# A change to a kernel

A Trainium2 kernel in Tile. Each change is traced through the code before it is run; then its result is given, and at the end why.

## The inputs

The reference program's inputs, by name, type and shape:

~~~text
x: float32 [16, 1024, 128]
adj: float32 [16, 1024, 1024]
nodemask: int32 [16, 1024]
L0_gnn_Wv: float32 [128, 128]
L0_gnn_bv: float32 [128]
L0_gnn_Wk: float32 [128, 128]
L0_gnn_bk: float32 [128]
L0_gnn_Wq: float32 [128, 128]
L0_gnn_bq: float32 [128]
L0_gnn_Wo: float32 [128, 128]
L0_gnn_bo: float32 [128]
L1_gnn_Wr1: float32 [128, 128]
L1_gnn_Wx1: float32 [128, 128]
L1_gnn_b1: float32 [128]
L1_gnn_g1: float32 [128]
L1_gnn_be1: float32 [128]
L1_gnn_Wr2: float32 [128, 128]
L1_gnn_Wx2: float32 [128, 128]
L1_gnn_b2: float32 [128]
L1_gnn_g2: float32 [128]
L1_gnn_be2: float32 [128]
L1_gnn_Wr3: float32 [128, 128]
L1_gnn_Wx3: float32 [128, 128]
L1_gnn_b3: float32 [128]
L1_gnn_g3: float32 [128]
L1_gnn_be3: float32 [128]
L1_gnn_Wl: float32 [384, 128]
L1_gnn_bl: float32 [128]
~~~

## The kernel

This version passes the check below. Parts that the changes do not touch are left out, as marked.

~~~python
from contextlib import ExitStack
import concourse.bass as bass
import concourse.tile as tile
from concourse import mybir
# ... lines 5 to 10 stand in the diff
AX = mybir.AxisListType
P = 128
B, N, D = 16, 1024, 128
NB = N // P
# ... lines 15 to 32 stand in the diff
    consts = ctx.enter_context(tc.tile_pool(name="consts", bufs=1))
    dram = ctx.enter_context(tc.tile_pool(name="dram", bufs=1, space=bass.MemoryType.DRAM))
    x2_d = [dram.tile([P, NB, D], F32, name=f"x2_d{b}") for b in range(B)]
    keep_d = [dram.tile([NB, B, P, P], BF, name=f"keep_d{s}") for s in range(NB)]
    adjT_d = [[dram.tile([P, NB, 512], F32, name=f"adjT_d{b}_{h}") for h in range(2)] for b in range(B)]
    jp = consts.tile([P, P], I32, name="jp")
    nc.gpsimd.iota(jp, pattern=[[1, P]], base=0, channel_multiplier=-1)
    identf = consts.tile([P, P], F32, name="identf")
    nc.vector.tensor_scalar(identf, jp, 0.0, None, op0=OP.is_equal)
    identb = consts.tile([P, P], BF, name="identb")
    nc.vector.tensor_scalar(identb, jp, 0.0, None, op0=OP.is_equal)
    ones = consts.tile([P, P], F32, name="ones")
    nc.vector.memset(ones, 1.0)
    eps = consts.tile([P, 1], F32, name="eps")
    nc.vector.memset(eps, EPS)
    def load_const(name, shape, src):
        t = consts.tile(shape, F32, name=name)
        nc.sync.dma_start(t, src)
        return t
    def column(name):
        return load_const("c_" + name, [P, 1], a[name].rearrange("(p o) -> p o", o=1))
    def row_all(name):
        ap = a[name]
        return load_const("r_" + name, [P, P], bass.AP(tensor=ap.tensor, offset=ap.offset, ap=[[0, P], [1, P]]))
    wq, wk, wv, wo = (load_const("w_" + n, [P, P], a[n]) for n in ("L0_gnn_Wq", "L0_gnn_Wk", "L0_gnn_Wv", "L0_gnn_Wo"))
    bq, bk = column("L0_gnn_bq"), column("L0_gnn_bk")
    bv = load_const("bv", [1, P], a["L0_gnn_bv"].rearrange("(o p) -> o p", o=1))
    bo = row_all("L0_gnn_bo")
    wr = [load_const(f"wr{k}", [P, P], a[f"L1_gnn_Wr{k}"]) for k in (1, 2, 3)]
    wx = [load_const(f"wx{k}", [P, P], a[f"L1_gnn_Wx{k}"]) for k in (1, 2, 3)]
    bs = [column(f"L1_gnn_b{k}") for k in (1, 2, 3)]
    gs = [column(f"L1_gnn_g{k}") for k in (1, 2, 3)]
    bes = [column(f"L1_gnn_be{k}") for k in (1, 2, 3)]
    wl = load_const("wl", [P, 3, P], a["L1_gnn_Wl"].rearrange("(k p) e -> p k e", p=P))
    bl = row_all("L1_gnn_bl")
    mfc = consts.tile([P, B * NB], F32, name="mfc")
    def layernorm_T(xt, hn, hT, small, psum, tag):
        st = small.tile([P, NB, nc.vector.BN_STATS_DIM], F32, name="ln_st")
        mv = small.tile([P, NB, 2], F32, name="ln_mv")
        sd = small.tile([P, NB], F32, name="ln_sd")
        for k in range(NB):
            nc.vector.bn_stats(st[:, k, :], xt[:, k, :])
            nc.vector.bn_aggr(mv[:, k, :], st[:, k, :])
            if k % 4 == 3:
                yield
        nc.scalar.activation(sd, mv[:, :, 1], AF.Sqrt, bias=eps)
        yield
        rs = small.tile([P, NB], F32, name="ln_rs")
        nc.vector.reciprocal(rs, sd)
        for k in range(NB):
            nc.vector.tensor_scalar(hn[:, k, :], xt[:, k, :], mv[:, k, 0:1], rs[:, k:k + 1],
                                    op0=OP.subtract, op1=OP.mult)
            if k % 4 == 3:
                yield
        for g in range(2):
            pt = psum.tile([P, 4, P], F32, name=tag)
            for k in range(4):
                nc.tensor.transpose(pt[:, k, :], hn[:, 4 * g + k, :], identf)
            yield
            nc.scalar.activation(hT[:, 512 * g:512 * g + 512], pt.rearrange("p a b -> p (a b)"), AF.Relu)
        yield
    with ExitStack() as s1:
        dil = s1.enter_context(tc.tile_pool(name="dil", bufs=1))
        dsm = s1.enter_context(tc.tile_pool(name="dsm", bufs=2))
        att = s1.enter_context(tc.tile_pool(name="att", bufs=2))
        dps = s1.enter_context(tc.tile_pool(name="dps", bufs=1, space=bass.MemoryType.PSUM))
        aps = s1.enter_context(tc.tile_pool(name="aps", bufs=2, space=bass.MemoryType.PSUM))
        zero = dil.tile([P, P], BF, name="zero")
        nc.vector.memset(zero, 0.0)
        same = dil.tile([P, B], F32, name="same")
        nc.vector.tensor_reduce(same, identf.rearrange("p (s b) -> p b s", b=B), axis=AX.X, op=OP.add)
        num_w = dil.tile([P, P], BF, name="num_w")
        nc.vector.tensor_scalar(num_w.rearrange("p (s b) -> p s b", b=B),
                                same[:, None, :].to_broadcast([P, NB, B]), U, None, op0=OP.mult)
        off_w = dil.tile([P, P], BF, name="off_w")
        nc.vector.scalar_tensor_tensor(off_w, jp, 0.0, num_w, op0=OP.is_gt, op1=OP.mult)
        seg = dil.tile([P, NB], F32, name="seg")
        nc.vector.tensor_reduce(seg, identf.rearrange("p (s b) -> p s b", b=B), axis=AX.X, op=OP.add)
        thr = dil.tile([P, NB], F32, name="thr")
        nc.vector.tensor_scalar(thr, seg, -1.5, 2.0, op0=OP.mult, op1=OP.add)
        qn = dil.tile([P, N], F32, name="qn")
        nmi = att.tile([P, N], I32, name="nmi", tag="hn", bufs=1)
        for s in range(NB):
            nc.sync.dma_start(nmi[16 * s:16 * s + 16, :], nodemask)
        nc.vector.tensor_scalar(qn, nmi, 0.0, 2048.0 * U2, op0=OP.is_equal, op1=OP.mult)
        nc.vector.tensor_scalar(qn, qn, HALF_Q * U2, None, op0=OP.add)
        nmr = att.tile([P, P], I32, name="nmr", tag="oT")
        nc.sync.dma_start(nmr, nodemask.rearrange("b (k i) -> (b k) i", i=P))
        nmf = att.tile([P, P], F32, name="nmf", tag="o")
        nc.vector.tensor_copy(nmf, nmr)
        pt = aps.tile([P, P], F32, name="pm")
        nc.tensor.transpose(pt, nmf, identf)
        nc.vector.tensor_copy(mfc, pt)
        W = {}
        def load_rows(I, c):
            if c == 0:
                W[I] = dil.tile([P, P, P], BF, name="W", bufs=2)
            stg = dil.tile([P, 8, P], F32, name="stg", bufs=3)
            for s in range(NB):
                nc.sync.dma_start(stg[16 * s:16 * s + 16],
                                  adj[:, I * P + 8 * c:I * P + 8 * c + 8, s * P:(s + 1) * P])
            nc.gpsimd.tensor_scalar(W[I][:, 8 * c:8 * c + 8, :], stg, 0.0, U, op0=OP.is_gt, op1=OP.mult)
        KC = {}
        def load_keep(J, c):
            KC[c] = dil.tile([P, 16, P], BF, name="kc", bufs=3)
            src = keep_d[J].rearrange("I b j m -> (I b) j m")
            nc.sync.dma_start(KC[c][:16 * J], src[:16 * J, 16 * c:16 * c + 16, :])
        def step(I, r):
            w, n = W[I], I * P + r
            row = w[:, r, :]
# ... lines 143 to 150 left out
            sf, first, big, last = t[:, 1:2], t[:, 2:3], t[:, 3:4], t[:, 4:5]
# ... lines 152 to 165 left out
        def flip(I, g):
            if g == 0:
                KT[I] = dil.tile([P, P, P], BF, name="kt")
            pt = dps.tile([P, 8, P], BF, name="pt")
            for k in range(8):
                nc.tensor.transpose(pt[:, k, :], W[I][:, 8 * g + k, :], identb)
            nc.scalar.activation(KT[I][:, :, 8 * g:8 * g + 8], pt.rearrange("j m p -> j p m"), AF.Identity,
                                 scale=-1.0, bias=1.0)
# ... lines 174 to 176 left out
        def dilation():
            for c in range(16):
                load_rows(0, c)
            for I in range(NB):
# ... lines 181 to 183 left out
                for r in range(P):
                    if I and r % 16 == 0:
                        q = 16 * I
                        rows = W[I][:q, r:r + 16, :]
# ... lines 188 to 198 left out
        def load_adj(t):
            ad = att.tile([P, N], F32, name="adj", bufs=3)
            nc.sync.dma_start(ad, adj[t // NB, (t % NB) * P:(t % NB + 1) * P, :])
            return ad
        def load_x(b):
            xt = att.tile([P, NB, D], F32, name="xt")
            nc.sync.dma_start(xt, x_in[b].rearrange("(k p) d -> p k d", p=P))
            return xt
        def attention():
# ... lines 208 to 211 left out
            def mask_bias(t):
                NM[t] = att.tile([P, N], F32, name="nb")
                nc.gpsimd.tensor_scalar(NM[t], AD[t], 1.0, NEG, op0=OP.subtract, op1=OP.mult)
# ... lines 215 to 219 left out
                hn = att.tile([P, NB, D], F32, name="hn", bufs=1)
                hT = att.tile([P, N], F32, name="hT", bufs=1)
                yield from layernorm_T(xt, hn, hT, att, aps, "pm")
                qT = att.tile([P, N], F32, name="qT", bufs=1)
                kT = att.tile([P, N], F32, name="kT", bufs=1)
# ... lines 225 to 227 left out
                        pp = aps.tile([P, 512], F32, name="pm")
# ... lines 229 to 232 left out
                    pp = aps.tile([P, 4, P], F32, name="pm")
# ... lines 234 to 244 left out
                    lg = att.tile([P, N], F32, name="lg")
                    ps = []
                    for g in range(2):
                        p = aps.tile([P, 512], F32, name="ps")
# ... lines 249 to 265 left out
                def values(q):
                    lg, m = E.pop(q), S.pop(q)
                    eT = att.tile([P, NB, P], F32, name="eT")
                    for g in range(2):
                        pe = aps.tile([P, 4, P], F32, name="pe")
                        for k in range(4):
                            j = 4 * g + k
                            nc.tensor.transpose(pe[:, k, :], lg[:, j * P:(j + 1) * P], identf)
                        yield
                        nc.scalar.activation(eT[:, 4 * g:4 * g + 4, :], pe, AF.Copy)
                    nc.vector.reciprocal(m[:, 2:3], m[:, 1:2])
                    po = aps.tile([P, P], F32, name="pm")
                    for j in range(NB):
                        nc.tensor.matmul(po, v[:, j, :], eT[:, j, :], start=(j == 0), stop=(j == NB - 1))
                    yield
                    oT = att.tile([P, P], F32, name="oT")
                    nc.scalar.activation(oT, po, AF.Copy)
                    pw = aps.tile([P, P], F32, name="pm")
                    nc.tensor.matmul(pw, oT, wo, start=True, stop=True)
                    yield
                    o = att.tile([P, P], F32, name="o")
                    nc.vector.scalar_tensor_tensor(o, pw, m[:, 2:3], bo, op0=OP.mult, op1=OP.add)
                    nc.vector.scalar_tensor_tensor(xt[:, q, :], o, 0.0, xt[:, q, :], op0=OP.max, op1=OP.add)
# ... lines 289 to 295 left out
        pieces = B * (2 + 1 + 2 + 3 + 4 + 2 + NB * (5 + 4) + 1)
        at = attention()
        live, done = True, 0
        for i, _ in enumerate(dilation()):
# ... lines 300 to 304 left out
    with ExitStack() as s2:
        keepp = s2.enter_context(tc.tile_pool(name="keepp", bufs=1))
        work = s2.enter_context(tc.tile_pool(name="work", bufs=2))
        psw = s2.enter_context(tc.tile_pool(name="psw", bufs=2, space=bass.MemoryType.PSUM))
        rT = keepp.tile([P, B, N], F32, name="rT")
        stats = keepp.tile([P, B * 2, nc.vector.BN_STATS_DIM], F32, name="stats")
        def project(hT, w):
            hr = work.tile([P, NB, P], F32, name="hr")
            for g in range(2):
                pp = psw.tile([P, 4, P], F32, name="pm")
# ... lines 315 to 326 left out
            pq = psw.tile([P, NB], F32, name="pm")
            for i in range(NB):
                nc.tensor.matmul(pq[:, i:i + 1], sq[:, i * P:(i + 1) * P], ones[:, 0:1], start=True, stop=True)
            n = work.tile([P, 4, NB], F32, name="nrm")
# ... lines 331 to 338 left out
                pb = psw.tile([P, 4, P], F32, name="pm")
# ... lines 340 to 346 left out
        def batchnorm(k):
            m = keepp.tile([P, 8], F32, name=f"bn{k}")
            nc.vector.bn_aggr(m[:, 0:2], stats)
            nc.scalar.activation(m[:, 2:3], m[:, 1:2], AF.Sqrt, bias=eps)
            nc.vector.reciprocal(m[:, 3:4], m[:, 2:3])
            nc.vector.tensor_mul(m[:, 4:5], m[:, 3:4], gs[k])
            nc.vector.tensor_mul(m[:, 5:6], m[:, 0:1], m[:, 4:5])
            nc.vector.tensor_sub(m[:, 6:7], bes[k], m[:, 5:6])
            return m[:, 4:5], m[:, 6:7]
        with ExitStack() as s3:
            r1 = s3.enter_context(tc.tile_pool(name="r1", bufs=2))
            ps1 = s3.enter_context(tc.tile_pool(name="ps1", bufs=2, space=bass.MemoryType.PSUM))
# ... lines 359 to 362 left out
                xt = r1.tile([P, NB, D], F32, name="xt")
# ... lines 364 to 377 left out
                hn = r1.tile([P, NB, D], F32, name="hn", bufs=1)
                hT = r1.tile([P, N], F32, name="hT", bufs=1)
# ... lines 380 to 382 left out
                ob = work.tile([P, N], F32, name="ob")
                sq = work.tile([P, N], F32, name="sq", bufs=1)
# ... lines 385 to 395 left out
                    dg = r1.tile([P, 4], F32, name="dg")
# ... lines 397 to 402 left out
                def turn(s, aT):
                    an = AN.pop(s)
                    c = (s % 4) * P
                    for g in range(2):
                        pt = psw.tile([P, 4, P], F32, name="pt")
                        for k in range(4):
                            nc.tensor.transpose(pt[:, k, :], an[:, 4 * g + k, :], identf)
                        nc.scalar.activation(aT[:, 4 * g:4 * g + 4, c:c + P], pt, AF.Copy)
# ... lines 411 to 422 left out
                        po = ps1.tile([P, 512], F32, name="po")
# ... lines 424 to 429 left out
        with ExitStack() as s3:
            r2 = s3.enter_context(tc.tile_pool(name="r2", bufs=2))
            ps2 = s3.enter_context(tc.tile_pool(name="ps2", bufs=2, space=bass.MemoryType.PSUM))
# ... lines 433 to 438 left out
            def head(b, s, t):
                hT = r2.tile([P, N], F32, name="hT")
                nc.vector.tensor_scalar(hT, rT[:, b, :], s, t, op0=OP.mult, op1=OP.add)
                return hT
            def output_part(k, hT, b, use):
                for g in range(2):
                    pz = psw.tile([P, 4, P], F32, name="pt")
# ... lines 446 to 461 left out
                    ob = work.tile([P, N], F32, name="ob")
                    sq = work.tile([P, N], F32, name="sq", bufs=1)
                    for g in range(2):
                        po = ps2.tile([P, 512], F32, name="po")
# ... lines 466 to 485 left out
                xt = r2.tile([P, NB, D], F32, name="xt")
# ... lines 487 to 516 left out
~~~

## The check

Each version is built for the chip and then run in the instruction-level simulator with its race detector on. The run must end, and the outputs must be finite and agree with the reference within bounds. A version can fail by a data race, a semaphore race, a deadlock, NaN or inf, wrong values, a read of memory that it has not written, or a refusal by the build. The simulator fills memory that was never written with NaN and refuses most reads of bytes that still belong to an earlier tile. Tile gives a tile its slot at its first write; tiles of one tag take their slots in the order in which the code first writes them, while other ready work may be reordered; a deadlock over slots is found when the kernel is built.

## Change 1, to the kernel above

~~~diff
--- before.py
+++ after.py
@@ -5,6 +5,7 @@
 from concourse._compat import with_exitstack
 F32 = mybir.dt.float32
 BF = mybir.dt.bfloat16
+H16 = mybir.dt.float16
 I32 = mybir.dt.int32
 AF = mybir.ActivationFunctionType
 OP = mybir.AluOpType
@@ -15,18 +16,682 @@
 NEG = 9000000000000000.0
 EPS = 1e-5
 NORM_EPS2 = 1e-24
+PSUM = bass.MemoryType.PSUM
+T = 10
+C1 = 256
+S = P + C1
+ITER = 7
+ONE_K = 2.0 ** 40
+ZERO_K = 2.0 ** 126
+ROUND = 2.0 ** 23
+BIG = 4096.0
+XW = 132
+def _advance(gen, n=1):
+    for _ in range(n):
+        if next(gen, gen) is gen:
+            return False
+    return True
+class Dilation:
+    def __init__(self, ctx, tc, adj, accT, ones):
+        self.nc, self.adj = tc.nc, adj
+        nc = self.nc
+        self.accT, self.ones = accT, ones
+        self.sorted = 0
+        self.pool = ctx.enter_context(tc.tile_pool(name="dil", bufs=2))
+        self.psum = ctx.enter_context(tc.tile_pool(name="dps", bufs=2, space=PSUM))
+        own = self.pool
+        def const(name, shape, dtype=F32):
+            return own.tile(shape, dtype, name=name, bufs=1)
+        jp = const("d_jp", [P, P], I32)
+        nc.gpsimd.iota(jp, pattern=[[1, P]], base=0, channel_multiplier=-1)
+        self.identf, self.identb, self.identh = (const(f"d_id{i}", [P, P], t) for i, t in enumerate((F32, BF, H16)))
+        for t in (self.identf, self.identb, self.identh):
+            nc.vector.tensor_scalar(t, jp, 0.0, None, op0=OP.is_equal)
+        self.up = const("d_up", [P, P], BF)
+        nc.vector.tensor_scalar(self.up, jp, 0.0, None, op0=OP.is_gt)
+        self.after = const("d_after", [P, P], BF)
+        nc.vector.tensor_scalar(self.after, jp, 0.0, None, op0=OP.is_lt)
+        nc.vector.scalar_tensor_tensor(self.after, self.identb, BIG, self.after, op0=OP.mult, op1=OP.add)
+        self.onesb = const("d_ones", [P, P], BF)
+        nc.vector.memset(self.onesb, 1.0)
+        self.onesf = const("d_onesf", [P, P])
+        nc.vector.memset(self.onesf, 1.0)
+        self.half = const("d_half", [P, 1], BF)
+        nc.vector.memset(self.half, 0.5)
+        self.one_k = const("d_one_k", [P, 1])
+        nc.vector.memset(self.one_k, -ONE_K)
+        ii = const("d_ii", [P, S], I32)
+        nc.gpsimd.iota(ii, pattern=[[1, S]], base=1, channel_multiplier=0)
+        self.iota = const("d_iota", [P, S], H16)
+        nc.vector.tensor_copy(self.iota, ii)
+        mi = const("d_mi", [P, NB], I32)
+        nc.gpsimd.iota(mi, pattern=[[P, NB]], base=0, channel_multiplier=1)
+        self.node = const("d_node", [P, NB])
+        nc.vector.tensor_copy(self.node, mi)
+        self.node1 = const("d_node1", [P, NB, 2], H16)
+        nc.vector.memset(self.node1, 1.0)
+        nc.vector.tensor_copy(self.node1[:, :, 0], mi)
+        self.first = const("d_first", [P, 2, NB, 2], BF)
+        nc.vector.memset(self.first, 1.0)
+        self.away = [const(f"d_away{i}", [P, 2, NB, 2], BF) for i in range(2)]
+        for t in self.away:
+            nc.vector.memset(t, 1.0)
+        self.deg = const("d_deg", [P, B, NB])
+        self.zeros = const("d_zeros", [P, B, NB])
+        self.odd = const("d_odd", [P, B, NB])
+        self.loops = const("d_loops", [P, B])
+        self.sizes = const("d_sizes", [P, B, 2])
+        self.code = const("d_code", [P, B, S], H16)
+        self.own = const("d_own", [P, B, P], BF)
+        self.dcode = const("d_dcode", [P, B])
+        self.moved = const("d_moved", [P, B])
+        self.kept_deg = const("d_kdeg", [P, B])
+        self.slot = const("slot", [P, B, NB], I32)
+        self.A = {}
+    def load(self, b):
+        nc = self.nc
+        full = self.pool.tile([P, NB, N + P], BF, name="ab", bufs=2)
+        flat = full.rearrange("p k n -> p (k n)")
+        ab = flat[:, :NB * N].rearrange("p (k n) -> p k n", n=N)
+        self.A[b] = ab, flat.rearrange("p (k n) -> p k n", n=N + P)[:, :, :P]
+        for k in range(NB):
+            st = self.pool.tile([P, N], F32, name="st", bufs=3)
+            nc.sync.dma_start(st, self.adj[b, k * P:(k + 1) * P, :])
+            nc.scalar.activation(ab[:, k, :], st, AF.Exp, bias=self.one_k, scale=ONE_K,
+                                 accum_out=self.deg[:, b, k:k + 1])
+            junk = self.pool.tile([P, N], BF, name="junk", bufs=1)
+            nc.scalar.activation(junk, st, AF.Exp, scale=-ZERO_K, accum_out=self.zeros[:, b, k:k + 1])
+            yield
+        yield
+    def mirror(self, b):
+        nc = self.nc
+        ab, diag = self.A[b]
+        for k in range(NB):
+            pt = self.psum.tile([P, NB, P], BF, name="pd")
+            for j in range(k + 1):
+                nc.tensor.transpose(pt[:, j, :], ab[:, j, k * P:(k + 1) * P], self.identb)
+            junk = self.pool.tile([P, NB, P], BF, name="junkv", bufs=1)
+            nc.vector.scalar_tensor_tensor(junk[:, :k + 1].rearrange("p a b -> p (a b)"),
+                                           pt[:, :k + 1].rearrange("p a b -> p (a b)"), 1.0,
+                                           ab[:, k, :(k + 1) * P], op0=OP.mult, op1=OP.not_equal,
+                                           accum_out=self.odd[:, b, k:k + 1])
+            yield
+        junk = self.pool.tile([P, NB, P], BF, name="junkv", bufs=1)
+        nc.vector.scalar_tensor_tensor(junk, diag, 1.0, self.identb[:, None, :].to_broadcast([P, NB, P]),
+                                       op0=OP.mult, op1=OP.mult, accum_out=self.loops[:, b:b + 1])
+        yield
+    def sort(self, b0):
+        nc = self.nc
+        small = lambda name, shape, dtype=F32: self.pool.tile(shape, dtype, name=name)
+        both = slice(b0, b0 + 2)
+        deg = self.deg[:, both, :]
+        first, away = self.first, self.away[b0 // 2 % 2]
+        upper = []
+        for g in range(2):
+            up = self.pool.tile([P, NB, P], BF, name="du")
+            nc.vector.tensor_tensor(up, self.A[b0 + g][1], self.up[:, None, :].to_broadcast([P, NB, P]), op=OP.mult)
+            upper.append(up)
+        nc.vector.tensor_scalar(first[:, :, :, 0], deg, T + 0.5, None, op0=OP.is_lt)
+        yield
+        pf = self.psum.tile([P, 2, NB, 2], F32, name="pd")
+        for k in range(NB):
+            for g in range(2):
+                ab = self.A[b0 + g][0]
+                for j in range(k):
+                    nc.tensor.matmul(pf[:, g, k, :], ab[:, j, k * P:(k + 1) * P], away[:, g, j, :],
+                                     start=(j == 0), stop=False)
+                nc.tensor.matmul(pf[:, g, k, :], upper[g][:, k, :], first[:, g, k, :], start=(k == 0), stop=True)
+            nc.vector.scalar_tensor_tensor(away[:, :, k, 0], pf[:, :, k, 0], T + 0.5, deg[:, :, k],
+                                           op0=OP.add, op1=OP.is_gt)
+            yield
+        later = small("later", [P, 2, NB])
+        nc.vector.scalar_tensor_tensor(later, pf[:, :, :, 1], -1.0, deg, op0=OP.mult, op1=OP.add)
+        kind = small("kind", [P, 2, 2, NB], BF)
+        nc.vector.tensor_scalar(kind[:, :, 0, :], away[:, :, :, 0], -1.0, 1.0, op0=OP.mult, op1=OP.add)
+        nc.vector.scalar_tensor_tensor(kind[:, :, 1, :], later, 1.5, away[:, :, :, 0], op0=OP.is_lt, op1=OP.mult)
+        count = small("count", [P, 2, 2], BF)
+        with nc.allow_low_precision("counts of up to 8"):
+            nc.vector.tensor_reduce(count, kind, axis=AX.X, op=OP.add)
+        pp = self.psum.tile([P, 5, 2, 2, NB], F32, name="pd")
+        nc.tensor.matmul(pp[:, 0], self.up, kind, start=True, stop=False)
+        for s in range(1, NB):
+            nc.tensor.matmul(pp[:, 0, :, :, s:], self.onesb, kind[:, :, :, :NB - s], start=False, stop=(s == NB - 1))
+        nc.tensor.matmul(pp[:, 1, :, :, 0], self.onesb, count, start=True, stop=True)
+        yield
+        size = self.sizes[:, both, :]
+        nc.vector.tensor_copy(size, pp[:, 1, :, :, 0])
+        rank = small("rank", [P, 2, 2, NB])
+        nc.vector.tensor_copy(rank, pp[:, 0])
+        core, second = (size[:, :, i:i + 1].to_broadcast([P, 2, NB]) for i in range(2))
+        pos = small("pos", [P, 2, NB])
+        tmp = small("tmp", [P, 2, NB])
+        nc.vector.tensor_sub(pos, self.node[:, None, :].to_broadcast([P, 2, NB]), rank[:, :, 0, :])
+        nc.vector.tensor_sub(pos, pos, rank[:, :, 1, :])
+        nc.vector.tensor_add(pos, pos, core)
+        nc.vector.scalar_tensor_tensor(tmp, pos, P - 0.5, second, op0=OP.is_gt, op1=OP.mult)
+        nc.vector.tensor_add(pos, pos, tmp)
+        yield
+        for i in range(2):
+            nc.vector.scalar_tensor_tensor(tmp, rank[:, :, i, :], float(P * i), pos, op0=OP.add, op1=OP.subtract)
+            nc.vector.tensor_mul(tmp, tmp, kind[:, :, i, :])
+            nc.vector.tensor_add(pos, pos, tmp)
+        nc.vector.tensor_scalar(self.slot[:, both, :], pos, N - 1.0, None, op0=OP.min)
+        nc.vector.tensor_add(tmp, kind[:, :, 0, :], kind[:, :, 1, :])
+        pick = small("pick", [P, 2, NB])
+        nc.vector.scalar_tensor_tensor(pick, pos, 1.0, tmp, op0=OP.add, op1=OP.mult)
+        self.pick = pick
+        yield
+    def gather(self, b):
+        nc = self.nc
+        onehot = self.pool.tile([P, NB, S], H16, name="onehot", bufs=1)
+        for k in range(NB):
+            nc.vector.tensor_scalar(onehot[:, k, :], self.iota, self.pick[:, b % 2, k:k + 1], None, op0=OP.is_equal)
+            if k % 4 == 3:
+                yield
+        pi = self.psum.tile([P, 2], F32, name="pd")
+        for k in range(NB):
+            nc.tensor.matmul(pi, onehot[:, k, :P], self.node1[:, k, :], start=(k == 0), stop=(k == NB - 1))
+        row = self.pool.tile([P, 1], I32, name="row")
+        nc.vector.tensor_scalar(row, pi[:, 0:1], float(b * N), None, op0=OP.add)
+        used = self.pool.tile([P, 1], F32, name="used")
+        nc.vector.tensor_copy(used, pi[:, 1:2])
+        rows = self.pool.tile([P, N], F32, name="rows", bufs=1)
+        nc.gpsimd.indirect_dma_start(out=rows, out_offset=None, in_=self.adj.rearrange("b n m -> (b n) m"),
+                                     in_offset=bass.IndirectOffsetOnAxis(ap=row[:, 0:1], axis=0))
+        yield
+        left = self.pool.tile([P, N], F32, name="left", bufs=1)
+        nc.vector.tensor_tensor_scan(left[:, ::-1], rows[:, ::-1], rows[:, ::-1], 0.0, op0=OP.add, op1=OP.bypass)
+        codes = self.pool.tile([P, N], H16, name="codes", bufs=1)
+        nc.vector.scalar_tensor_tensor(codes, rows, 1023.0, left, op0=OP.mult, op1=OP.add)
+        yield
+        pt = self.psum.tile([P, NB, P], H16, name="pd")
+        for k in range(NB):
+            nc.tensor.transpose(pt[:, k, :], codes[:, k * P:(k + 1) * P], self.identh)
+        turned = self.pool.tile([P, NB, P], H16, name="turned", bufs=1)
+        nc.scalar.activation(turned, pt, AF.Copy)
+        yield
+        pq = self.psum.tile([P, S], F32, name="pd")
+        for k in range(NB):
+            nc.tensor.matmul(pq, turned[:, k, :], onehot[:, k, :], start=(k == 0), stop=(k == NB - 1))
+        yield
+        dg = self.pool.tile([P, P], BF, name="dg")
+        nc.vector.scalar_tensor_tensor(dg, pq[:, :P], used, self.identf, op0=OP.mult, op1=OP.mult,
+                                       accum_out=self.dcode[:, b:b + 1])
+        nc.vector.tensor_scalar(self.own[:, b, :], dg, 512.0, None, op0=OP.is_gt)
+        nc.vector.scalar_tensor_tensor(self.code[:, b, :P], pq[:, :P], used, self.up, op0=OP.mult, op1=OP.mult)
+        nc.scalar.activation(self.code[:, b, P:], pq[:, P:], AF.Copy, scale=used)
+        self.A.pop(b)
+        yield
+    def solve(self, b0, b1):
+        nc = self.nc
+        G = b1 - b0
+        small = lambda name, bufs=1: self.pool.tile([P, B], F32, name=name, bufs=bufs)[:, :G]
+        base, even, big, skip, mid, theta, hit, half = (small(f"s{i}") for i in range(8))
+        nc.vector.tensor_scalar(base, self.dcode[:, b0:b1], 0.5, -511.75, op0=OP.mult, op1=OP.add)
+        y = base
+        def thresholds(y):
+            nc.vector.tensor_scalar(half, y, ROUND, ROUND, op0=OP.add, op1=OP.subtract)
+            nc.vector.tensor_tensor(even, y, half, op=OP.is_lt)
+            nc.vector.tensor_scalar(big, y, 5.0, None, op0=OP.is_gt)
+            nc.vector.tensor_mul(skip, even, big)
+            nc.vector.tensor_scalar(mid, y, 0.5, 8192.0, op0=OP.is_gt, op1=OP.mult)
+            nc.vector.scalar_tensor_tensor(mid, y, 5.0, mid, op0=OP.is_lt, op1=OP.mult)
+            nc.vector.scalar_tensor_tensor(theta, skip, 1023.5, mid, op0=OP.add, op1=OP.add)
+            nc.vector.scalar_tensor_tensor(hit, half, 1025.0, big, op0=OP.add, op1=OP.mult)
+        def live(b, cols, width):
+            g = b - b0
+            m1 = self.pool.tile([P, S], BF, name="m1")[:, :width]
+            m2 = self.pool.tile([P, S], BF, name="m2")[:, :width]
+            nc.vector.tensor_scalar(m1, self.code[:, b, cols], theta[:, g:g + 1], None, op0=OP.is_gt)
+            nc.vector.tensor_scalar(m2, self.code[:, b, cols], 1.0, hit[:, g:g + 1], op0=OP.add, op1=OP.is_equal)
+            nc.vector.tensor_sub(m1, m1, m2)
+            return m1
+        for it in range(ITER):
+            thresholds(y)
+            py = self.psum.tile([P, B], F32, name="pd")
+            for b in range(b0, b1):
+                m = live(b, slice(0, P), P)
+                nc.tensor.matmul(py[:, b - b0:b - b0 + 1], m, self.half, start=True, stop=True)
+                if b % 2:
+                    yield
+            new = small("y", 2)
+            nc.vector.tensor_add(new, base, py[:, :G])
+            last, y = y, new
+            yield
+        nc.vector.tensor_tensor(self.moved[:, b0:b1], last, y, op=OP.not_equal)
+        thresholds(y)
+        thl, htl, um1, u = (small(f"t{i}") for i in range(4))
+        nc.vector.tensor_scalar(thl, theta, BIG - 1024.0, None, op0=OP.add)
+        nc.vector.scalar_tensor_tensor(htl, half, BIG + 1.0, big, op0=OP.add, op1=OP.mult)
+        nc.vector.tensor_scalar(u, self.dcode[:, b0:b1], -1023.0, None, op0=OP.add)
+        nc.vector.tensor_scalar(um1, self.dcode[:, b0:b1], -1024.0, None, op0=OP.add)
+        slots = self.pool.tile([P, 2], F32, name="slots", bufs=1)
+        nc.vector.tensor_scalar(slots[:, 0:1], self.node[:, 0:1], 0.0, None, op0=OP.add)
+        nc.vector.tensor_scalar(slots[:, 1:2], self.node[:, 0:1], float(P), None, op0=OP.add)
+        yield
+        for b in range(b0, b1):
+            g = b - b0
+            m = live(b, slice(0, S), S)
+            po = self.psum.tile([P, 2 + 2 * P], F32, name="pd")
+            for s in range(2):
+                nc.tensor.matmul(po[:, s:s + 1], m[:, P + s * P:P + (s + 1) * P], self.half, start=True, stop=True)
+            pl = po[:, 2:2 + P]
+            nc.tensor.matmul(pl, m[:, :P], self.after, start=True, stop=False)
+            nc.tensor.matmul(pl, self.own[:, b, :], self.after, start=False, stop=True)
+            yield
+            valid = self.pool.tile([P, 2], F32, name="valid")
+            nc.vector.tensor_scalar(valid, slots, self.sizes[:, b, 1:2], None, op0=OP.is_lt)
+            nc.vector.scalar_tensor_tensor(self.ones[:, b, :], po[:, :2], 0.25, valid, op0=OP.is_lt, op1=OP.mult)
+            low, l2 = (self.pool.tile([P, P], BF, name=f"low{i}") for i in range(2))
+            nc.vector.tensor_scalar(low, pl, um1[:, g:g + 1], thl[:, g:g + 1], op0=OP.add, op1=OP.is_gt)
+            nc.vector.tensor_scalar(l2, pl, u[:, g:g + 1], htl[:, g:g + 1], op0=OP.add, op1=OP.is_equal)
+            nc.vector.tensor_sub(low, low, l2)
+            pa = po[:, 2 + P:]
+            nc.tensor.matmul(pa, low, self.identb, start=True, stop=False)
+            nc.tensor.matmul(pa, self.identb, low, start=False, stop=True)
+            yield
+            acc = self.pool.tile([P, P], F32, name="acc")
+            kd = self.kept_deg[:, b:b + 1]
+            nc.vector.scalar_tensor_tensor(acc, pa, 1.0, self.onesf, op0=OP.min, op1=OP.mult, accum_out=kd)
+            rd = self.pool.tile([P, 2], F32, name="rd")
+            nc.vector.tensor_scalar(rd[:, 0:1], kd, 1.0, None, op0=OP.max)
+            nc.vector.reciprocal(rd[:, 1:2], rd[:, 0:1])
+            nc.vector.tensor_scalar(acc, acc, rd[:, 1:2], None, op0=OP.mult)
+            pt = self.psum.tile([P, P], F32, name="pd")
+            nc.tensor.transpose(pt, acc, self.identf)
+            nc.scalar.activation(self.accT[:, b, :], pt, AF.Copy)
+            yield
+    def steps(self):
+        for b0 in range(0, B, 2):
+            for b in (b0, b0 + 1):
+                yield from self.load(b)
+                yield from self.mirror(b)
+            yield from self.sort(b0)
+            self.sorted = b0 + 2
+            for b in (b0, b0 + 1):
+                yield from self.gather(b)
+            if b0 == B - 6:
+                yield from self.solve(0, B - 4)
+        yield from self.solve(B - 4, B)
+    def verdict(self, nodemask, keep):
+        nc = self.nc
+        good = self.pool.tile([P, 8], F32, name="good", bufs=1)
+        wide = lambda: self.pool.tile([P, P], F32, name="wide", bufs=2)
+        flat = lambda t: t.rearrange("p a b -> p (a b)")
+        w = wide()
+        nc.vector.tensor_add(w, flat(self.deg), flat(self.zeros))
+        nc.vector.tensor_scalar(w, w, float(N), None, op0=OP.subtract)
+        v = wide()
+        nc.vector.tensor_mul(v, w, w)
+        nc.vector.tensor_scalar(v, v, 0.25, None, op0=OP.is_lt)
+        nc.vector.tensor_reduce(good[:, 0:1], v, axis=AX.X, op=OP.min)
+        w = wide()
+        nc.vector.tensor_scalar(w, flat(self.odd), 0.5, None, op0=OP.is_lt)
+        nc.vector.tensor_reduce(good[:, 1:2], w, axis=AX.X, op=OP.min)
+        for i, (src, limit, op) in enumerate(((self.loops, NB - 0.5, OP.is_gt), (self.sizes[:, :, 0], P + 0.5, OP.is_lt),
+                                              (self.sizes[:, :, 1], C1 + 0.5, OP.is_lt), (self.moved, 0.5, OP.is_lt))):
+            w = wide()
+            nc.vector.tensor_scalar(w[:, :B], src, limit, None, op0=op)
+            nc.vector.tensor_reduce(good[:, 2 + i:3 + i], w[:, :B], axis=AX.X, op=OP.min)
+        nm = self.pool.tile([P, P], I32, name="nm", bufs=1)
+        nc.sync.dma_start(nm, nodemask.rearrange("b (k i) -> (b k) i", i=P))
+        w = wide()
+        nc.vector.tensor_scalar(w, nm, 0.0, None, op0=OP.not_equal)
+        nc.vector.tensor_scalar(v, nm, 1.0, None, op0=OP.is_equal)
+        nc.vector.tensor_mul(w, w, v)
+        nc.vector.tensor_reduce(good[:, 6:7], w, axis=AX.X, op=OP.min)
+        nc.vector.tensor_reduce(good[:, 7:8], good[:, 0:7], axis=AX.X, op=OP.min)
+        bad = self.pool.tile([P, 1], BF, name="bad", bufs=1)
+        nc.vector.tensor_scalar(bad, good[:, 7:8], -1.0, 1.0, op0=OP.mult, op1=OP.add)
+        pb = self.psum.tile([P, 1], F32, name="pd")
+        nc.tensor.matmul(pb, self.onesb, bad, start=True, stop=True)
+        flag = keep.tile([P, 1], I32, name="flag")
+        nc.vector.tensor_copy(flag, pb)
+        return flag
+@with_exitstack
+def gnn_kernel(ctx: ExitStack, tc: tile.TileContext, a, out):
+    nc = tc.nc
+    with tc.tile_pool(name="verdict", bufs=1) as vp:
+        flag = fast(tc, a, out, vp)
+        bad = nc.values_load(flag[0:1, 0:1])
+    tc.strict_bb_all_engine_barrier()
+    with tc.If(bad > 0):
+        general(tc, a, out)
+@with_exitstack
+def fast(ctx: ExitStack, tc: tile.TileContext, a, out, vp):
+    nc = tc.nc
+    x_in, adj = a["x"], a["adj"]
+    ctx.enter_context(tc.manual_schedule())
+    consts = ctx.enter_context(tc.tile_pool(name="consts", bufs=1))
+    dram = ctx.enter_context(tc.tile_pool(name="dram", bufs=1, space=bass.MemoryType.DRAM))
+    x2_d = [dram.tile([N, XW], F32, name=f"x2_d{b}") for b in range(B)]
+    out_rows = out.rearrange("b n d -> (b n) d")
+    jp = consts.tile([P, P], I32, name="jp")
+    nc.gpsimd.iota(jp, pattern=[[1, P]], base=0, channel_multiplier=-1)
+    identf = consts.tile([P, P], F32, name="identf")
+    nc.vector.tensor_scalar(identf, jp, 0.0, None, op0=OP.is_equal)
+    ones = consts.tile([P, P], F32, name="ones")
+    nc.vector.memset(ones, 1.0)
+    eps = consts.tile([P, 1], F32, name="eps")
+    nc.vector.memset(eps, EPS)
+    ones3 = consts.tile([3, P], BF, name="ones3")
+    nc.vector.memset(ones3, 1.0)
+    def load_const(name, shape, src):
+        t = consts.tile(shape, F32, name=name)
+        nc.sync.dma_start(t, src)
+        return t
+    def column(name):
+        return load_const("c_" + name, [P, 1], a[name].rearrange("(p o) -> p o", o=1))
+    def row_all(name):
+        ap = a[name]
+        return load_const("r_" + name, [P, P], bass.AP(tensor=ap.tensor, offset=ap.offset, ap=[[0, P], [1, P]]))
+    def row_pieces(name):
+        ap = a[name]
+        v = load_const("v_" + name, [3, 4, P], bass.AP(tensor=ap.tensor, offset=ap.offset, ap=[[0, 3], [0, 4], [1, P]]))
+        pieces = consts.tile([3, 4, P], BF, name="p_" + name)
+        part = consts.tile([3, 4, P], BF, name="part")
+        acc = consts.tile([3, 4, P], F32, name="acc3")
+        nc.vector.memset(acc, 0.0)
+        for i in range(3):
+            nc.vector.tensor_copy(part, v)
+            nc.vector.scalar_tensor_tensor(acc, part, identf[:3, i:i + 1], acc, op0=OP.mult, op1=OP.add)
+            nc.vector.tensor_sub(v, v, part)
+        nc.vector.tensor_copy(pieces, acc)
+        return pieces.rearrange("p a b -> p (a b)")
+    wq, wk, wv, wo = (load_const("w_" + n, [P, P], a[n]) for n in ("L0_gnn_Wq", "L0_gnn_Wk", "L0_gnn_Wv", "L0_gnn_Wo"))
+    bq, bk = column("L0_gnn_bq"), column("L0_gnn_bk")
+    bv = load_const("bv", [1, P], a["L0_gnn_bv"].rearrange("(o p) -> o p", o=1))
+    bo = row_all("L0_gnn_bo")
+    wr = [load_const(f"wr{k}", [P, P], a[f"L1_gnn_Wr{k}"]) for k in (1, 2, 3)]
+    wx = [load_const(f"wx{k}", [P, P], a[f"L1_gnn_Wx{k}"]) for k in (1, 2, 3)]
+    bs = [row_pieces(f"L1_gnn_b{k}") for k in (1, 2, 3)]
+    gs = [column(f"L1_gnn_g{k}") for k in (1, 2, 3)]
+    bes = [column(f"L1_gnn_be{k}") for k in (1, 2, 3)]
+    wl = load_const("wl", [P, 3, P], a["L1_gnn_Wl"].rearrange("(k p) e -> p k e", p=P))
+    bl = row_pieces("L1_gnn_bl")
+    accT = consts.tile([P, B, P], F32, name="accT")
+    kept = consts.tile([P, B, 2], F32, name="kept")
+    def layernorm_T(xt, hn, hT, small, psum, tag):
+        st = small.tile([P, NB, nc.vector.BN_STATS_DIM], F32, name="ln_st")
+        mv = small.tile([P, NB, 2], F32, name="ln_mv")
+        sd = small.tile([P, NB], F32, name="ln_sd")
+        for k in range(NB):
+            nc.vector.bn_stats(st[:, k, :], xt[:, k, :D])
+            nc.vector.bn_aggr(mv[:, k, :], st[:, k, :])
+            if k % 4 == 3:
+                yield
+        nc.scalar.activation(sd, mv[:, :, 1], AF.Sqrt, bias=eps)
+        yield
+        rs = small.tile([P, NB], F32, name="ln_rs")
+        nc.vector.reciprocal(rs, sd)
+        for k in range(NB):
+            nc.vector.tensor_scalar(hn[:, k, :], xt[:, k, :D], mv[:, k, 0:1], rs[:, k:k + 1],
+                                    op0=OP.subtract, op1=OP.mult)
+            if k % 4 == 3:
+                yield
+        for g in range(2):
+            pt = psum.tile([P, 4, P], F32, name=tag)
+            for k in range(4):
+                nc.tensor.transpose(pt[:, k, :], hn[:, 4 * g + k, :], identf)
+            yield
+            nc.scalar.activation(hT[:, 512 * g:512 * g + 512], pt.rearrange("p a b -> p (a b)"), AF.Relu)
+        yield
+    with ExitStack() as s1:
+        dil = Dilation(s1, tc, adj, accT, kept)
+        att = s1.enter_context(tc.tile_pool(name="att", bufs=2))
+        aps = s1.enter_context(tc.tile_pool(name="aps", bufs=2, space=PSUM))
+        def load_adj(t):
+            ad = att.tile([P, N], F32, name="adj", bufs=3)
+            nc.sync.dma_start(ad, adj[t // NB, (t % NB) * P:(t % NB + 1) * P, :])
+            return ad
+        def load_x(b):
+            xt = att.tile([P, NB, XW], F32, name="xt")
+            nc.sync.dma_start(xt[:, :, :D], x_in[b].rearrange("(k p) d -> p k d", p=P))
+            nc.vector.tensor_copy(xt[:, :, D], dil.node)
+            return xt
+        def attention():
+            NT = B * NB
+            AD = {t: load_adj(t) for t in range(2)}
+            XT = {0: load_x(0)}
+            NM = {}
+            def mask_bias(t):
+                NM[t] = att.tile([P, N], F32, name="nb")
+                nc.gpsimd.tensor_scalar(NM[t], AD[t], 1.0, NEG, op0=OP.subtract, op1=OP.mult)
+            mask_bias(0)
+            for b in range(B):
+                xt = XT.pop(b)
+                if b + 1 < B:
+                    XT[b + 1] = load_x(b + 1)
+                hn = att.tile([P, NB, D], F32, name="hn", bufs=1)
+                hT = att.tile([P, N], F32, name="hT", bufs=1)
+                for _ in layernorm_T(xt, hn, hT, att, aps, "pm"):
+                    yield b, ""
+                qT = att.tile([P, N], F32, name="qT", bufs=1)
+                kT = att.tile([P, N], F32, name="kT", bufs=1)
+                v = att.tile([P, NB, D], F32, name="v", bufs=1)
+                for w, bias, o in ((wq, bq, qT), (wk, bk, kT)):
+                    for g in range(2):
+                        pp = aps.tile([P, 512], F32, name="pm")
+                        nc.tensor.matmul(pp, w, hT[:, 512 * g:512 * g + 512], start=True, stop=True)
+                        yield b, ""
+                        nc.scalar.activation(o[:, 512 * g:512 * g + 512], pp, AF.Relu, bias=bias)
+                for g in range(2):
+                    pp = aps.tile([P, 4, P], F32, name="pm")
+                    for k in range(4):
+                        j = 4 * g + k
+                        nc.tensor.matmul(pp[:, k, :], ones[0:1, :], bv, start=True, stop=False)
+                        nc.tensor.matmul(pp[:, k, :], hT[:, j * P:(j + 1) * P], wv, start=False, stop=True)
+                    yield b, ""
+                    nc.scalar.activation(v[:, 4 * g:4 * g + 4, :], pp, AF.Relu)
+                E, R = {}, {}
+                def scores(q):
+                    t = b * NB + q
+                    if t + 2 < NT:
+                        AD[t + 2] = load_adj(t + 2)
+                    lg = att.tile([P, N], F32, name="lg")
+                    pss = []
+                    for g in range(2):
+                        p = aps.tile([P, 512], F32, name="ps")
+                        nc.tensor.matmul(p, qT[:, q * P:(q + 1) * P], kT[:, 512 * g:512 * g + 512],
+                                         start=True, stop=True)
+                        pss.append(p)
+                        yield b, ""
+                    for g in range(2):
+                        c = slice(512 * g, 512 * g + 512)
+                        nc.vector.tensor_mul(lg[:, c], pss[g], AD[t][:, c])
+                    nc.gpsimd.tensor_add(lg, lg, NM.pop(t))
+                    AD.pop(t)
+                    if t + 1 < NT:
+                        mask_bias(t + 1)
+                    yield b, ""
+                    m = att.tile([P, 4], F32, name="m", bufs=3)
+                    nc.vector.tensor_reduce(m[:, 0:1], lg, axis=AX.X, op=OP.max, negate=True)
+                    nc.scalar.activation(lg, lg, AF.Exp, bias=m[:, 0:1], accum_out=m[:, 1:2])
+                    E[q], R[q] = lg, m
+                def values(q):
+                    lg, m = E.pop(q), R.pop(q)
+                    eT = att.tile([P, NB, P], F32, name="eT")
+                    for g in range(2):
+                        pe = aps.tile([P, 4, P], F32, name="pe")
+                        for k in range(4):
+                            j = 4 * g + k
+                            nc.tensor.transpose(pe[:, k, :], lg[:, j * P:(j + 1) * P], identf)
+                        yield b, ""
+                        nc.scalar.activation(eT[:, 4 * g:4 * g + 4, :], pe, AF.Copy)
+                    nc.vector.reciprocal(m[:, 2:3], m[:, 1:2])
+                    po = aps.tile([P, P], F32, name="pm")
+                    for j in range(NB):
+                        nc.tensor.matmul(po, v[:, j, :], eT[:, j, :], start=(j == 0), stop=(j == NB - 1))
+                    yield b, ""
+                    oT = att.tile([P, P], F32, name="oT")
+                    nc.scalar.activation(oT, po, AF.Copy)
+                    pw = aps.tile([P, P], F32, name="pm")
+                    nc.tensor.matmul(pw, oT, wo, start=True, stop=True)
+                    yield b, "rows"
+                    o = att.tile([P, P], F32, name="o")
+                    nc.vector.scalar_tensor_tensor(o, pw, m[:, 2:3], bo, op0=OP.mult, op1=OP.add)
+                    nc.vector.scalar_tensor_tensor(xt[:, q, :D], o, 0.0, xt[:, q, :D], op0=OP.max, op1=OP.add)
+                    nc.gpsimd.indirect_dma_start(
+                        out=x2_d[b], out_offset=bass.IndirectOffsetOnAxis(ap=dil.slot[:, b, q:q + 1], axis=0),
+                        in_=xt[:, q, :], in_offset=None)
+                for q in range(NB + 1):
+                    if q < NB:
+                        yield from scores(q)
+                    if q:
+                        yield from values(q - 1)
+        prep = dil.steps()
+        for b, part in attention():
+            while part == "rows" and dil.sorted <= b and _advance(prep):
+                pass
+            _advance(prep, 1)
+        while _advance(prep):
+            pass
+        flag = dil.verdict(a["nodemask"], vp)
+    with ExitStack() as s2:
+        big = s2.enter_context(tc.tile_pool(name="big", bufs=1))
+        work = s2.enter_context(tc.tile_pool(name="work", bufs=2))
+        ps = s2.enter_context(tc.tile_pool(name="ps", bufs=2, space=PSUM))
+        bufs = [big.tile([P, B, N], F32, name=f"h{i}") for i in range(2)]
+        stats = big.tile([P, B * 2, nc.vector.BN_STATS_DIM], F32, name="stats")
+        nodes = big.tile([P, B, NB], I32, name="nodes")
+        def load_x2(b):
+            xt = work.tile([P, NB, XW], F32, name="xt")
+            nc.sync.dma_start(xt, x2_d[b].rearrange("(k p) d -> p k d", p=P))
+            return xt
+        def mix(k, b, hT):
+            ph = ps.tile([P, 3, P], F32, name="ph")
+            for s in range(3):
+                nc.tensor.matmul(ph[:, s, :], hT[:, s * P:(s + 1) * P], wr[k], start=True, stop=True)
+            hr = work.tile([P, 3, P], F32, name="hr")
+            nc.scalar.activation(hr[:, 0, :], ph[:, 0, :], AF.Copy)
+            for s in range(2):
+                nc.scalar.activation(hr[:, s + 1, :], ph[:, s + 1, :], AF.Copy, scale=kept[:, b, s:s + 1])
+            po = ps.tile([P, NB, P], F32, name="po")
+            for g in range(2):
+                nc.tensor.matmul(po[:, 4 * g:4 * g + 4, :].rearrange("p a b -> p (a b)"), ones3, bs[k],
+                                 start=True, stop=False)
+            for i in range(NB - 1, -1, -1):
+                nc.tensor.matmul(po[:, i, :], hT[:, i * P:(i + 1) * P], wx[k], start=False, stop=(i > 2))
+            nc.tensor.matmul(po[:, 0, :], accT[:, b, :], hr[:, 0, :], start=False, stop=True)
+            for s in (1, 2):
+                nc.tensor.matmul(po[:, s, :], identf, hr[:, s, :], start=False, stop=True)
+            return po
+        def normed(po):
+            sq = work.tile([P, NB, P], F32, name="sq", bufs=1)
+            for g in range(2):
+                nc.scalar.activation(sq[:, 4 * g:4 * g + 4, :], po[:, 4 * g:4 * g + 4, :], AF.Square)
+            n = work.tile([P, 4, NB], F32, name="nrm")
+            nc.vector.tensor_reduce(n[:, 0], sq, axis=AX.X, op=OP.add)
+            nc.vector.tensor_scalar(n[:, 1], n[:, 0], NORM_EPS2, None, op0=OP.max)
+            nc.scalar.activation(n[:, 2], n[:, 1], AF.Sqrt)
+            nc.vector.reciprocal(n[:, 3], n[:, 2])
+            ob = work.tile([P, NB, P], F32, name="ob")
+            for g in range(2):
+                c = slice(4 * g, 4 * g + 4)
+                nc.vector.tensor_mul(ob[:, c, :], po[:, c, :], n[:, 3, c, None].to_broadcast([P, 4, P]))
+            return ob
+        def turn(b, ob, dst):
+            for g in range(2):
+                pt = ps.tile([P, 4, P], F32, name="pt")
+                for k in range(4):
+                    nc.tensor.transpose(pt[:, k, :], ob[:, 4 * g + k, :], identf)
+                d = dst[:, b, 512 * g:512 * g + 512]
+                nc.scalar.activation(d, pt.rearrange("p a b -> p (a b)"), AF.Relu)
+                nc.vector.bn_stats(stats[:, 2 * b + g, :], d)
+        def batchnorm(k):
+            m = big.tile([P, 8], F32, name=f"bn{k}")
+            nc.vector.bn_aggr(m[:, 0:2], stats)
+            nc.scalar.activation(m[:, 2:3], m[:, 1:2], AF.Sqrt, bias=eps)
+            nc.vector.reciprocal(m[:, 3:4], m[:, 2:3])
+            nc.vector.tensor_mul(m[:, 4:5], m[:, 3:4], gs[k])
+            nc.vector.tensor_mul(m[:, 5:6], m[:, 0:1], m[:, 4:5])
+            nc.vector.tensor_sub(m[:, 6:7], bes[k], m[:, 5:6])
+            return m[:, 4:5], m[:, 6:7]
+        def head(buf, b, st):
+            nc.gpsimd.tensor_scalar(buf[:, b, :], buf[:, b, :], st[0], st[1], op0=OP.mult, op1=OP.add)
+            return buf[:, b, :]
+        XT = {0: load_x2(0), 1: load_x2(1)}
+        def enter(b):
+            xt = XT.pop(b)
+            nc.vector.tensor_copy(nodes[:, b, :], xt[:, :, D])
+            hn = work.tile([P, NB, D], F32, name="hn", bufs=1)
+            hT = work.tile([P, N], F32, name="hT")
+            for _ in layernorm_T(xt, hn, hT, work, ps, "pt"):
+                pass
+            if b + 2 < B:
+                XT[b + 2] = load_x2(b + 2)
+            return hT
+        prev = None
+        hT = enter(0)
+        for b in range(B):
+            po = mix(0, b, hT)
+            if b + 1 < B:
+                hT = enter(b + 1)
+            if prev:
+                turn(*prev)
+            prev = (b, normed(po), bufs[0])
+        turn(*prev)
+        for k in (1, 2):
+            st = batchnorm(k - 1)
+            src = bufs[k - 1]
+            H = {b: head(src, b, st) for b in range(2)}
+            if k == 2:
+                XT = {0: load_x2(0), 1: load_x2(1)}
+            prev = None
+            for b in range(B):
+                hT = H.pop(b)
+                po = mix(k, b, hT)
+                if k == 2:
+                    xt = XT.pop(b)
+                    first = bufs[0][:, b, :]
+                    PZ = []
+                    for g in range(2):
+                        pz = ps.tile([P, 4, P], F32, name="ph")
+                        nc.tensor.matmul(pz.rearrange("p a b -> p (a b)"), ones3, bl, start=True, stop=False)
+                        for i in range(4):
+                            c = slice((4 * g + i) * P, (4 * g + i + 1) * P)
+                            nc.tensor.matmul(pz[:, i, :], first[:, c], wl[:, 0, :], start=False, stop=False)
+                            nc.tensor.matmul(pz[:, i, :], hT[:, c], wl[:, 1, :], start=False, stop=True)
+                        PZ.append(pz)
+                if prev:
+                    turn(*prev)
+                if k == 2:
+                    rows = first.rearrange("p (a b) -> p a b", a=NB)
+                    for g in range(2):
+                        nc.vector.tensor_add(rows[:, 4 * g:4 * g + 4, :], PZ[g], xt[:, 4 * g:4 * g + 4, :D])
+                    if b + 2 < B:
+                        XT[b + 2] = load_x2(b + 2)
+                if b + 2 < B:
+                    H[b + 2] = head(src, b + 2, st)
+                prev = (b, normed(po), bufs[1])
+            turn(*prev)
+        st = batchnorm(2)
+        H = {b: head(bufs[1], b, st) for b in range(2)}
+        for b in range(B):
+            nc.vector.tensor_scalar(nodes[:, b, :], nodes[:, b, :], float(b * N), None, op0=OP.add)
+        for b in range(B):
+            hT = H.pop(b)
+            rows = bufs[0][:, b, :].rearrange("p (a b) -> p a b", a=NB)
+            for g in range(2):
+                pz = ps.tile([P, 4, P], F32, name="ph")
+                for i in range(4):
+                    c = slice((4 * g + i) * P, (4 * g + i + 1) * P)
+                    nc.tensor.matmul(pz[:, i, :], hT[:, c], wl[:, 2, :], start=True, stop=True)
+                nc.vector.tensor_add(rows[:, 4 * g:4 * g + 4, :], rows[:, 4 * g:4 * g + 4, :], pz)
+            if b + 2 < B:
+                H[b + 2] = head(bufs[1], b + 2, st)
+            for k in range(NB):
+                nc.gpsimd.indirect_dma_start(out=out_rows,
+                                             out_offset=bass.IndirectOffsetOnAxis(ap=nodes[:, b, k:k + 1], axis=0),
+                                             in_=rows[:, k, :], in_offset=None)
+    return flag
 U = 2.0 ** -11
 U2 = 2.0 ** -22
 HALF = 0.5002
 HALF_Q = -0.0012
 T_HALF = 5.5
-def _advance(gen, n=1):
-    for _ in range(n):
-        if next(gen, gen) is gen:
-            return False
-    return True
 @with_exitstack
-def gnn_kernel(ctx: ExitStack, tc: tile.TileContext, a, out):
+def general(ctx: ExitStack, tc: tile.TileContext, a, out):
     nc = tc.nc
     x_in, adj, nodemask = a["x"], a["adj"], a["nodemask"]
     ctx.enter_context(tc.manual_schedule())
~~~

### Trace

1. Hunks, in order.
- Hunk 1 adds `H16`.
- Hunk 2 adds constants (`S = 384`, `XW = 132`) and moves `_advance` up.
- It adds `Dilation`: SBUF pool `dil`, PSUM pool `dps` (tag `pd`, bufs 2).
- It adds a new `gnn_kernel`: `fast`, `values_load`, a barrier, `tc.If(bad > 0)`.
- It adds `fast`: `consts`, DRAM `x2_d[b]` [1024, 132], `att`/`aps`, then `big`/`work`/`ps`; indirect scatters into `x2_d` and `out`.
- The old kernel is renamed `general`, printed body unchanged.

2. Do the PSUM banks fit? Stage `s1`: `pd` is at most 2048 B (`pt` [8,128] bf16; `pq` 1536 B; `po` 1032 B), 2 banks; `pm`, `ps`, `pe` take 2 each; total 8. Stage `s2`: `ph` 2, `po` 4096 B × 2 = 4, `pt` 2; total 8. Both stages land exactly on the limit.

3. Does SBUF fit in `s1`? Bytes per partition, 32 B padding, `BN_STATS_DIM` taken as 6.
- `dil`: constants 24288; `ab` 36864, `st` 12288, `junk` 2048, `junkv` 2048; sort 5056; gather 19072; solve 6176; verdict 1600. Sum 109440.
- `att`: `adj` 12288, `xt` 2 × 4224 = 8448, `nb` 8192, five single tiles 20480, `lg` 8192, `eT` 8192, `oT`+`o` 2048, small tiles 736. Sum 68576.
- `consts` 33440 (`row_pieces` 15360 and `accT` 8192 among them); `flag` 32.
Total 211488 against about 208 KiB = 212992, the usable size in the Trainium skill, "SBUF — State Buffer". The margin is about 1,300 B. Stage `s2`: 132448 + 36992 + 33472 = 202912, inside the limit.

4. Does `diag` read unwritten bytes of `ab`? `full` has 9216 elements; `load` writes `flat[:, :8192]`. `diag` row k starts at 1152k: k=0 covers 0..127, k=3 covers 3456..3583 (row 3, columns 384..511), k=7 covers 8064..8191. The highest index is 8191, so the 1024-element tail is never touched.

5. Do accumulation groups clear each other's bits? In `sort`, `pf[:, g, k, :]` opens with `start=(j == 0)`, or `start=(k == 0)` at k=0, and closes before the next group opens. A later start clears bits and leaves data, so `pf[:, :, :, 1]` survives for `later`. `pp[:, 1, :, :, 0]` starts after s=7 has finished `pp[:, 0]`. In `solve`, `pl` and `pa` each run start and finish back to back. In `mix`, the `ones3` matmul covers a whole bank with `start=True`, and all later matmuls add with `start=False`; the same holds for `pz` at k=2. The Trainium skill, "PSUM — Partial Sum Buffer", states that the last-matmul flag has no effect on the bits, so the early `stop=(i > 2)` leaves the sums intact.

6. Are the operands legal? Matmul pairs match in dtype: `ab`/`away`, `up`/`kind`, `m`/`half`, `ones3`/`bs` bf16; `onehot`/`node1`, `turned`/`onehot` fp16; `accT`/`hr` fp32. Each VectorE instruction has at most one PSUM tensor input. GpSimd touches SBUF and DRAM only. The bf16 reduce into `count` sits under `allow_low_precision`. `codes` is at most 1023 + 1024 = 2047, exact in fp16. On `AF.Copy` with a pointer `scale` and on the reversed scan with `OP.bypass`, the Trainium skill does not say; both stay open as build risks.

7. Can a tag starve? `ab` (2): last read in `sort(b0)`, before `load(b0 + 2)`. `y` (2): trip 3 takes the slot of trip 1, which has no later reader; the end needs only trips 6 and 7. `adj` (3): t, t+1, t+2 live. `lg` (2): q and q−1. `xt` in `att` (2): b and b+1. `ph` at k=2: the `mix` tile is released by the `hr` copies, then two `pz` tiles hold both slots until the `tensor_add` pair, which precedes the next `mix`. `wide` (2): `v` holds one slot until the `nm` test; each later `w` is fully read before the next is written, so the other slot serves them from the free pool. No cycle forms.

8. Is `dil.slot` written before the scatter reads it? `values` yields `"rows"` before the scatter; the driver advances `prep` while `dil.sorted <= b`. For b=0, `self.sorted = 2` is set only after `sort(0)` has traced the write of `self.slot[:, 0:2, :]`. For b=7 the bound is 8, for b=15 it is 16. That `while` line orders the write first.

9. Who writes the bytes of the new, wider `xt`? The tile is `[P, NB, XW]`, columns 0..131.
- `nc.sync.dma_start(xt[:, :, :D], ...)` writes columns 0..127.
- `nc.vector.tensor_copy(xt[:, :, D], dil.node)` writes column 128.
- `scalar_tensor_tensor(xt[:, q, :D], ...)` rewrites 0..127.
No memset and no other write names `xt` in stage `s1`. The scatter reads `in_=xt[:, q, :]`, all 132 columns. At b=0, q=0 that is bytes 0..527 of the slot, of which 516..527 (columns 129..131) are unwritten on all 128 partitions. At q=7 the gap is bytes 4212..4223. At b=1 the second slot has the same gap. From b=2 to b=15 the slot comes from an earlier `xt`, and these columns are still not written under the new tile. The read is data-independent and occurs in all 128 scatters: a read of memory the kernel has not written.

10. Where do those columns go afterwards? `load_x2` copies all 132 columns back. Compute reads only `:D` and column `D` (`layernorm_T`, `nodes`, the `tensor_add` into `rows`), so the NaN fill does not reach `out`. The fault is the read itself, not a corrupted output.

11. Remaining places. `accT` and `kept` are written by `solve(0, 12)` (at b0 = 10, after `gather(11)`) and `solve(12, 16)`, covering all 16 batches before `mix`. `stats[:, 2b+g]` is filled for all 32 entries before each `batchnorm`. At k=2, `turn` overwrites `bufs[1][:, b−1]` after both of its matmul readers, and `rows` overwrites `first` after the `pz` matmuls. Full coverage of `x2_d[b]` requires `slot` to be a permutation, which depends on the input when the core exceeds 128 nodes; that read comes in `s2`, later than step 9. Much of `general` is left out; it runs after the barrier, later still.

12. Weighing. Space, banks, slots and accumulation flags close, SBUF by about 1,300 B only. The build risks of steps 3 and 6 would come first but are only possible. The read in step 9 is certain on every schedule and is reached at the first scatter, b=0, q=0, ahead of any `s2` or numeric effect. The forecast is a failure on the unwritten columns 129..131 of `xt`; a NaN report on the same bytes, or a pass if the DMA carries them through unchecked, ranks below it.

Verdict before the run: it reads memory that it has not written, or goes out of bounds (chance of passing: 27 in 100).

### Result

The version read memory that it had not written, or went out of bounds.

~~~text
RuntimeError: Attempt to read data for sbuf tensor xt_264 (id: 81) accessed memory that's partially uninitialized
~~~

## Trying a fix

Step 9 found it. `xt_264` (id 81) is likely the `att` tile `xt`, and "partially uninitialized" fits its columns 129 to 131 in the scatter's `in_=xt[:, q, :]`. A repair must write them in `load_x`; narrowing the scatter alone would leave `x2_d` gaps for `load_x2`.

~~~diff
--- before.py
+++ after.py
@@ -449,4 +449,5 @@
             nc.sync.dma_start(xt[:, :, :D], x_in[b].rearrange("(k p) d -> p k d", p=P))
             nc.vector.tensor_copy(xt[:, :, D], dil.node)
+            nc.vector.memset(xt[:, :, D + 1:], 0.0)
             return xt
         def attention():
~~~

With the DMA on columns 0 to 127, the copy on 128 and the memset on 129 to 131, each `xt` row is written before its scatter, and `x2_d` receives whole rows. No tile or slot is added, and the build already fitted. The remaining risk is what the early stop hid: `slot` not being a permutation, a race around the scatters, the loaded flag, or values out of bounds. A pass is more likely than not. Chance of passing: 76 in 100.

The patched version stopped with an error in the simulator.

~~~text
RuntimeError: I-12709: start=False matmul into po_12705 outside an open accumulation group in that PSUM bank (none started, already stopped, or the data belongs to another group): missing start=True?
~~~

### A second try, on top of the first

The first fault is gone, since the `xt` message no longer appears; one that it hid now shows. The message names a `start=False` matmul into `po_12705` outside an open group of its PSUM bank. In `mix`, one `ones3` matmul with `start=True` opens a group over a whole bank, blocks 4 to 7 for g=1. The loop begins at i=7 with `stop=(i > 2)`, so its stop closes that group, and i=6 adds after it; I-12709 is likely that matmul. Bank 0 has the same slip at i=3, and in `accT` and the `identf` pair. `pz` at k=2 repeats it, with `stop=True` on each i. A repair must put one stop on the last matmul into each bank. Moving the stops keeps the shared bias matmul and all sums; extra starts would clear neighbours' bits.

~~~diff
--- before.py
+++ after.py
@@ -573,8 +573,8 @@
                                  start=True, stop=False)
             for i in range(NB - 1, -1, -1):
-                nc.tensor.matmul(po[:, i, :], hT[:, i * P:(i + 1) * P], wx[k], start=False, stop=(i > 2))
-            nc.tensor.matmul(po[:, 0, :], accT[:, b, :], hr[:, 0, :], start=False, stop=True)
+                nc.tensor.matmul(po[:, i, :], hT[:, i * P:(i + 1) * P], wx[k], start=False, stop=(i == 4))
+            nc.tensor.matmul(po[:, 0, :], accT[:, b, :], hr[:, 0, :], start=False, stop=False)
             for s in (1, 2):
-                nc.tensor.matmul(po[:, s, :], identf, hr[:, s, :], start=False, stop=True)
+                nc.tensor.matmul(po[:, s, :], identf, hr[:, s, :], start=False, stop=(s == 2))
             return po
         def normed(po):
@@ -653,5 +653,5 @@
                             c = slice((4 * g + i) * P, (4 * g + i + 1) * P)
                             nc.tensor.matmul(pz[:, i, :], first[:, c], wl[:, 0, :], start=False, stop=False)
-                            nc.tensor.matmul(pz[:, i, :], hT[:, c], wl[:, 1, :], start=False, stop=True)
+                            nc.tensor.matmul(pz[:, i, :], hT[:, c], wl[:, 1, :], start=False, stop=(i == 3))
                         PZ.append(pz)
                 if prev:
~~~

Each bank now has one start and one stop: i=4 for blocks 4 to 7, s=2 for blocks 0 to 3, i=3 for each `pz`. Blocks without their own stop are read after the bank's stop, as `rank` reads `pp[:, 0]` after a stop on its last column, which ran. Sums, space and order stay the same. The risk left lies in later code not yet reached: the final scatters, the flag and the value bounds. A pass is likely. Chance of passing: 80 in 100.

The patched version passed the check.

The pass covers both patches together; the `pz` edit was never tested alone, and nothing ran on a chip. Nor does the pass show whether `general`, which writes `out` anew when the flag is raised, had to run. The `memset` cures the gap. The moved stops leave the sums unchanged and only satisfy the check's group rule. Nothing is given up but the time of one small `memset` in each `load_x`. Two musts are false: "must write them in `load_x`", since `XW = 129` leaves no gap, and "must put one stop on the last matmul into each bank", since separate groups per block also serve.

## Why change 1 failed

Two rules of the check decide the case. A DMA's read of a tile's bytes, as here the scatter's, must find them all written. The original `xt` was `[P, NB, D]`, filled whole by its DMA, so no column could lack a writer.

The second rule concerns PSUM. In this kernel a matmul with `start=False` needs a group still open in its bank, and the runs fit a stop that closes the bank's group rather than one block's. The printed groups of the original each carry their own start and stop, as in `start=(j == 0), stop=(j == NB - 1)`. Change 1 shared one bias start among four blocks yet kept stops block by block.

On a chip the three stray columns would travel to `x2_d[b]` and back, where compute takes only `:D` and column `D`; by the code they never reach `out`. The stop flag has no observable effect there, by the page that step 5 names, so the sums would be the same with either placement. By this reading only the checker objects to both faults (not run on a chip).

The trace in hindsight. The forecast of the first failure was right, and step 9 decided it; the byte ranges 516..527 and 4212..4223 recount. Step 3 rested on a guess, `BN_STATS_DIM` taken as 6. Reaching the simulator settles that the build accepted the space, the pointer `scale` on `AF.Copy` and the reversed scan of step 6, and found no slot cycle (step 7). Step 6 was wrong to call the pointer `scale` unstated: the Trainium skill, "ScalarE: Activation LUTs", gives the scale as an immediate or a per-partition pointer operand.

Step 5 looked at `stop=(i > 2)` and judged it by the chip's bits alone; that holds for the sums, but the check also asks for an open group, so a second fault stood at the line it cleared. Step 11's doubt on full coverage of `x2_d[b]` is settled for the check's input by the pass of the patched version, not for other inputs.

To carry over. When a tile's row is widened to carry an extra column and a DMA moves the whole row with `:`, list the columns each writer covers and compare their union with the allocated width; padding that no line writes is refused at the read even if nothing later uses it. When one `start=True` matmul serves several blocks of a PSUM bank, put the stop on the last matmul that adds to that group, so that no `start=False` matmul follows it before a new start.
